# A change to a kernel

A Trainium2 kernel in raw Bass. Each change is traced through the code before it is run; then its result is given, and at the end why.

## The inputs

From the reference program:

~~~python
kernel_name = 'mk_prb_d1_jaxref_r4_5c1961'
~~~

The reference program's inputs, by name, type and shape:

~~~text
L0_attn_hidden_states: float32 [4, 1024, 256]
L0_attn_attn_norm_w: float32 [256]
L0_attn_Wq: float32 [256, 128]
L0_attn_Wk: float32 [256, 128]
L0_attn_Wv: float32 [256, 256]
L0_attn_Wg: float32 [256, 256]
L0_attn_Wgk1: float32 [256, 16]
L0_attn_Wgk2: float32 [16, 128]
L0_attn_bgk2: float32 [128]
L0_attn_gnorm_w: float32 [64]
L0_attn_Wo: float32 [256, 256]
L0_attn_mlp_norm_w: float32 [256]
L0_attn_W_gate: float32 [256, 704]
L0_attn_W_up: float32 [256, 704]
L0_attn_W_down: float32 [704, 256]
L0_ffn_norm_scale: float32 [256]
L0_ffn_w_router: float32 [8, 256]
L0_ffn_w_up: float32 [8, 1408, 256]
L0_ffn_w_down: float32 [8, 256, 704]
~~~

## The kernel

This version passes the check below. Parts that the changes do not touch are left out, as marked.

~~~python
from contextlib import ExitStack
import concourse.bass as bass
from concourse import mybir
ALU = mybir.AluOpType
ACT = mybir.ActivationFunctionType
AX = mybir.AxisListType.X
RMAX = bass.bass_isa.ReduceOp.max
F32 = mybir.dt.float32
F32R = mybir.dt.float32r
F16 = mybir.dt.float16
I32 = mybir.dt.int32
P = 128
U = 4
# ... lines 14 to 16 left out
class Tile:
    def __init__(self, h, q):
        self.h, self.q = h, q
        self.i = h * U + q
    def back(self, k):
        d = (self.q - k) // U
        return Tile(self.h + d if d else self.h, (self.q - k) % U)
def wait(eng, sem, value):
    if isinstance(value, int) and value <= 0:
        return
    eng.wait_ge(sem, value)
def rep(ap, axis, n):
    a = ap.unsqueeze(axis)
    shape = list(a.shape)
    shape[axis] = n
    return a.to_broadcast(shape)
def program(nc, x, wqk, wvg, wgk1t, wgk2, bgk2, gnw, anw, mnw, fnw, wr, wo, wup, wdn, out):
    NTOK, D = x.shape
    NT = NTOK // P
    KD = D // P
    E = wr.shape[2]
# ... lines 38 to 48 left out
    MT = (NTOK * TOPK + E * (P - 1)) // P
    TT = NT + MT
# ... lines 51 to 58 left out
    with ExitStack() as ctx:
# ... lines 60 to 62 left out
        def sem(name):
            if name not in made:
                made[name] = ctx.enter_context(nc.semaphore(name))
            return made[name]
# ... lines 67 to 74 left out
        scores = sb("scores", [P, NT, E])
        ids = sb("ids", [P, TT], I32)
        tab = sb("tab", [P, TT, 3])
        etab = sb("etab", [P, TT], I32)
# ... lines 79 to 84 left out
        ids2 = sb("ids2", [P, TT], I32)
# ... lines 86 to 136 left out
        xin = over("xin", [P, U, D])
# ... lines 138 to 187 left out
        oh1 = over("oh1", [P, NT, E])
        oh2 = over("oh2", [P, NT, E])
        ohs = over("ohs", [P, NT, E])
        sc2 = over("sc2", [P, NT, E])
        ex = over("ex", [P, NT, E])
        m1 = over("m1", [P, NT])
        m2 = over("m2", [P, NT])
# ... lines 195 to 197 left out
        em2 = over("em2", [P, NT])
# ... lines 199 to 211 left out
        NCST = 14 + 4 + NH + 7
        def part(r, first, n, p=P):
            return wall[0:p, bass.ds(r, 1), first:first + n].rearrange("p o n -> p (o n)")
        def up_ap(e, lo, k):
# ... lines 216 to 224 stand in the diff
            for q in range(U):
                step(E - 1, q, (E - 1) * U + q, E, False)
            for i in range(NT, NT + 2 * U):
                step(i // U, i % U, i)
            last = (TT - 1) // U
            with eng.Fori(E + 2, last) as h:
                for q in range(U):
                    step(h, q, (E + 2) * U + q)
            for i in range(last * U, TT + tail):
                step(i // U, i % U, i)
        block = ctx.enter_context(nc.Block())
        wsem = sem("weights_loaded")
        def phase1_done(eng):
            eng.wait_ge(sem("wo_done"), NT)
            eng.wait_ge(sem("n_ready"), NT)
            eng.wait_ge(sem("og1_ready"), NT)
            eng.wait_ge(sem("base_ready"), NT)
            for s in range(2):
                eng.wait_ge(sem(f"row_out{s}"), 16 * NT // 2)
                eng.wait_ge(sem(f"n_out{s}"), 16 * NT // 2)
# ... lines 245 to 250 stand in the diff
                (w1r[:, :, CR:CO], wr.rearrange("k p n -> p k n")),
                (w1r[:, :, CO:NC1], wo.rearrange("k p n -> p k n")),
                (gk1_sb[:], wgk1t), (gk2_sb[:], wgk2), (bgk[:], bgk2),
                (anw_sb[:], anw), (fnw_sb[:], fnw), (mnw_sb[:], mnw),
                (gnw_sb[0:dv, :], gnw), (gnw_sb[dv:2 * dv, :], gnw),
            ):
                sp.dma_start(dst, src).then_inc(wsem, 16)
            sp.dma_start(stage_u[:], wup[0].rearrange("k p n -> p k n")).then_inc(sem("stage_u_in"), 16)
            sp.dma_start(stage_d[:, 0:KH - 1, :], wdn[0, 0:(KH - 1) * P, :].rearrange("(c p) n -> p c n", p=P)).then_inc(sem("stage_d_in"), 16)
# ... lines 260 to 269 stand in the diff
                if i + 2 < NT:
                    load(t.back(-2))
                if 0 <= i - 1 < NT:
                    sp.wait_ge(sem("xr_ready"), l.i + 1)
                    sp.dma_start(rows[bass.ds(l.i * P, P), :], xr[:, l.q % 2, :]).then_inc(sem(f"row_out{l.q % 2}"), 16)
                d = l.back(4)
                if 0 <= i - 5 < NT:
                    sp.wait_ge(sem("n_ready"), d.i + 1)
                    sp.dma_start(rows[bass.ds(d.i * P + ROW2, P), :], n_sb[:, d.q % 2, :]).then_inc(sem(f"n_out{d.q % 2}"), 16)
                    sp.wait_ge(sem("base_ready"), d.i + 1)
                    sp.dma_start(out[bass.ds(d.i * P, P), :], b_sb[:, d.q % 2, :]).then_inc(sem(f"base_out{d.q % 2}"), 16)
            def dense(t, free=True):
                if free:
                    sp.wait_ge(sem("xt_done"), t.i - U + 1)
                sp.dma_start(xg[:, t.q, :], rows[bass.ds(t.i * P + ROW2, P), :]).then_inc(sem(f"x_den{t.q}"), 16)
            def weights_up(e):
                sp.wait_ge(sem("up_lo"), 2 * e)
                sp.dma_start(stage_u[:], wup[bass.ds(e, 1), :, :, :].rearrange("o k p n -> p (o k) n")).then_inc(sem("stage_u_in"), 16)
            def weights_dn(e):
# ... lines 289 to 296 stand in the diff
                for q in range(U):
                    body(h, q, 2 * U + q)
            weights_up(1)
            weights_dn(1)
            sp.wait_ge(sem("n_out0"), 16 * U // 2)
            sp.wait_ge(sem("n_out1"), 16 * U // 2)
            for q in range(U):
                dense(Tile(0, q), False)
            for i in range(NT - U, NT + 5):
                body(i // U, i % U, i)
            sp.wait_ge(sem("n_out0"), 16 * NT // 2)
            sp.wait_ge(sem("n_out1"), 16 * NT // 2)
            def group(h):
                dense(Tile(h + 1, 0))
                dense(Tile(h + 1, 1))
                weights_up(h + 2)
                dense(Tile(h + 1, 2))
                weights_dn(h + 2)
                dense(Tile(h + 1, 3))
            group(0)
            with sp.Fori(1, E - 1) as h:
                group(h)
            for q in range(U):
                sp.wait_ge(sem(f"meta_out{q}"), 16 * NT * TOPK // U)
            sp.dma_start(meta_sb[:], meta.rearrange("(j p) c -> p j c", p=P)).then_inc(sem("meta_in"), 16)
        @block.gpsimd
        def _(pool):
# ... lines 324 to 340 left out
            g.dma_start(meta.rearrange("(j p) c -> p j c", p=P), padm[:]).then_inc(sem("added"), 16)
# ... lines 342 to 368 left out
            def body(h, q, i):
                t = Tile(h, q)
                S = i < NT
                l = t.back(1)
                a, c, d = l.back(1), l.back(3), l.back(4)
                if 0 <= i - 4 < NT:
                    pool.wait_ge(sem("rh_ready"), c.i + 1)
                    wait(pool, sem("og1_ready"), c.i)
                    g.tensor_tensor(rhp[:], rh[:], half[:], ALU.pow).then_inc(sem("rhp_ready"), 1)
                if 0 <= i - 5 < NT:
                    pool.wait_ge(sem("s2e_ready"), d.i + 1)
                    wait(pool, sem("n_ready"), d.i - 1)
                    g.tensor_tensor(r2[:, d.q % 2:d.q % 2 + 1], s2e[:, d.q % 2:d.q % 2 + 1], half[:, 0:1], ALU.pow).then_inc(sem("r2_ready"), 1)
                if 0 <= i - 4 < NT:
                    pool.wait_ge(sem("og1_ready"), c.i + 1)
                    wait(pool, sem("t2_done"), c.i - 1)
                    g.tensor_tensor(og[:, c.q % 2, :], og1[:], gs[:, c.q % 2, :], ALU.mult).then_inc(sem("og_ready"), 1)
                if 0 <= i - 5 < NT:
                    pool.wait_ge(sem("x2_ready"), d.i + 1)
                    wait(pool, sem(f"base_out{(d.q + 1) % 2}"), 8 * (d.i - 1 - (d.q + 1) % 2) + 16)
                    g.tensor_tensor(b_sb[:, d.q % 2, :], x2[:, d.q % 2, :], xs[:, d.q, :], ALU.add).then_inc(sem("base_ready"), 1)
                if S:
                    pool.wait_ge(sem("ve_ready"), 2 * t.i + 2)
                    wait(pool, sem("xr_ready"), t.i - 1)
                    g.tensor_tensor(sd[:, q % 2, :], ve[:], half[:, 0:2], ALU.pow).then_inc(sem("sd_ready"), 1)
                if 0 <= i - 1 < NT:
                    pool.wait_ge(sem("xn_ready"), l.i + 1)
                    wait(pool, sem("base_ready"), l.i - U + 1)
                    g.tensor_tensor(xs[:, l.q, :], xin[:, l.q, :], xn[:, l.q, :], ALU.add).then_inc(sem("xs_ready"), 1)
                if 0 <= i - 2 < NT:
                    pool.wait_ge(sem("qe_ready"), a.i + 1)
                    wait(pool, sem("a_done"), a.i - 1)
# ... lines 401 to 407 stand in the diff
                    allreduce(1)
# ... lines 409 to 420 stand in the diff
                def scales():
                    g.tensor_copy(tabslot[:, x_.q, :], tab[:, bass.ds(x_.i, 1), :].rearrange("p o c -> p (o c)")).then_inc(sem("tab_ready"), 1)
# ... lines 423 to 428 stand in the diff
                    g.tensor_copy(idslot[:, w.q, 1:2], ids2[:, bass.ds(w.i, 1)]).then_inc(sem("sid_ready"), 1)
                if i == NT:
                    scales()
                    pool.wait_ge(sem("ids_full"), 2)
                if NT <= i < TT:
                    wait(pool, sem("xt_done"), t.i - 3)
                    g.tensor_copy(idslot[:, q, 0:1], ids[:, bass.ds(t.i, 1)]).then_inc(sem("id_ready"), 1)
                places = [(t.back(U), q)] * (U <= i < NT) + [(t, U + q)] * (NT - U <= i < NT)
                if i == U:
                    pool.wait_ge(sem("slots_ready"), 2)
                for m_, r in places:
                    if r == q:
                        wait(pool, sem(f"meta_out{q}"), (h - 1) * 16 * TOPK)
                    for k in range(TOPK):
                        g.tensor_copy(ptok[:, r, k, :], pairs[:, bass.ds(m_.i, 1), k, :].rearrange("p o c -> p (o c)")).then_inc(sem("pt_ready"), 1)
                        g.tensor_copy(pslot[:, r, k:k + 1], slot_i[:, bass.ds(m_.i, 1), k]).then_inc(sem("pt_ready"), 1)
                if places:
                    pool.wait_ge(sem("pt_ready"), (t.i - U + 1 + (i - NT + U + 1) * (len(places) == 2)) * 2 * TOPK)
                if add:
                    pool.wait_ge(sem("sid_ready"), w.i + 1)
                if NT <= i < TT:
                    pool.wait_ge(sem("id_ready"), t.i - NT + 1)
                if 0 <= i - 2 < TT and i != NT:
                    scales()
                if NT <= i < TT:
                    g.indirect_dma_start(out=xg[:, q, :], out_offset=None, in_=rows,
                                         in_offset=bass.IndirectOffsetOnAxis(ap=idslot[:, q, 0:1], axis=0)).then_inc(sem(f"x_gat{q}"), 16)
                if add:
                    g.indirect_dma_start(out=out, out_offset=bass.IndirectOffsetOnAxis(ap=idslot[:, w.q, 1:2], axis=0),
                                         in_=yo[:, w.q, :], in_offset=None, bounds_check=NTOK - 1, oob_is_err=False,
                                         compute_op=ALU.add).then_inc(sem("added"), 16)
                for m_, r in places:
                    for k in range(TOPK):
                        g.indirect_dma_start(out=meta, out_offset=bass.IndirectOffsetOnAxis(ap=pslot[:, r, k:k + 1], axis=0),
                                             in_=ptok[:, r, k, :], in_offset=None).then_inc(sem(f"meta_out{q}"), 16)
                if e is not None and q in (1, 2):
                    n = q - 1
                    pool.wait_ge(sem("pr_up" if n == 0 else "pr_dn"), e + 1)
# ... lines 467 to 473 stand in the diff
            s = nc.scalar
            act.preload_act_table_set("natural_log_exp_and_others")
            for k in range(KD):
# ... lines 477 to 484 left out
            def body(h, q, i):
                t = Tile(h, q)
# ... lines 487 to 495 left out
                if 0 <= i - 5 < NT:
                    act.wait_ge(sem("x2_ready"), d.i + 1)
                    s.activation(sq2[:], x2[:, dp, :], ACT.Square, accum_out=s2[:, dp:dp + 1]).then_inc(sem("s2_ready"), 1)
                if A:
# ... lines 500 to 502 left out
                    s.activation(e1[:], au[:], ACT.Exp, scale=-1.0).then_inc(sem("e1_ready"), 1)
# ... lines 504 to 519 left out
                if A:
                    wait(act, sem("lg_ready"), a.i)
                    s.activation(eg[:], bank[2][:, DV:2 * DV], ACT.Exp, scale=-1.0).then_inc(sem("eg_ready"), 1)
# ... lines 523 to 525 left out
                if A:
                    act.wait_ge(sem("bs_ready"), a.i + 1)
                    wait(act, sem("st_steps"), 5 * (a.i - 1))
                    s.activation(eb[:, ap, :], bs[:], ACT.Exp, scale=GSCALE).then_inc(sem("eb_ready"), 1)
                    wait(act, sem("ke_ready"), a.i)
                    s.activation(enb[:], bs[:], ACT.Exp, scale=-GSCALE).then_inc(sem("enb_ready"), 1)
# ... lines 532 to 538 left out
                    s.activation(n_sb[:, dp, :], x2[:, dp, :], ACT.Copy, scale=r2[:, dp:dp + 1]).then_inc(sem("n_ready"), 1)
                if A:
                    act.wait_ge(sem("lg_ready"), a.i + 1)
                    wait(act, sem("gs_ready"), a.i)
# ... lines 543 to 562 stand in the diff
                if 0 <= i - 2 < TT:
                    act.wait_ge(sem("ht_done"), d.i + 1)
                    wait(act, sem("dn_done"), d.i)
                    s.activation(hT_h[:, 0:4, :].rearrange("p c n -> p (c n)"), bank[5][:], ACT.Copy).then_inc(sem("hth_ready"), 1)
                    s.activation(hT_h[:, 4, :], bank[6][:, 0:P], ACT.Copy).then_inc(sem("hth_ready"), 1)
                    s.activation(hT_h[0:HT, 5, :], bank[6][0:HT, P:2 * P], ACT.Copy).then_inc(sem("hth_ready"), 1)
                if 0 <= i - 3 < TT:
                    act.wait_ge(sem("dn_done"), y.i + 1)
                    wait(act, sem("added"), 16 * (y.i - 2))
                    s.activation(yo[:, y.q, :], bank[7][:, 0:D], ACT.Copy, scale=tabslot[:, y.q, 2:3]).then_inc(sem("y_ready"), 1)
                if i < TT:
                    act.wait_ge(sem("xt_done"), t.i + 1)
                    wait(act, sem("up_done"), 3 * (t.i - 1))
                    s.activation(xT_h[:, q % 2].rearrange("p k n -> p (k n)"), bank[0][:, 0:D], ACT.Copy, scale=XS).then_inc(sem("xth_ready"), 1)
                if 0 <= i - 1 < TT:
                    act.wait_ge(sem("tab_ready"), u.i + 1)
                    for n, (o, w) in enumerate(SL):
                        act.wait_ge(sem("up_done"), 3 * u.i + n + 1)
# ... lines 581 to 593 stand in the diff
            v = nc.vector
            dve.wait_ge(wsem, 16 * 12)
            dve.wait_ge(sem("gk_done"), 2)
            for k in range(KD):
# ... lines 598 to 606 left out
            for k in range(KD):
                dve.wait_ge(sem("w1_hi"), k + 1)
                v.tensor_tensor(w1l[:, k, :], w1r[:, k, :], w1h[:, k, :].bitcast(F32), ALU.subtract).then_inc(sem("w1_lo"), 1)
            dve.wait_ge(sem("cst"), NCST)
            def amax_up(e, n):
                dve.wait_ge(sem("stage_u_in"), (e + 1) * 16)
                v.tensor_reduce(pm[:], stage_u[:], AX, ALU.max, apply_absolute_value=True).then_inc(sem("pm_steps"), 1)
                dve.wait_ge(sem("pm_steps"), 2 * e + 1)
                v.tensor_tensor(pmn[:], pm[:], nabs[:, n, :], ALU.mult).then_inc(sem("pm_steps"), 1)
                dve.wait_ge(sem("pm_steps"), 2 * e + 2)
                v.tensor_reduce(pr[:, 0:1], pmn[:], AX, ALU.max).then_inc(sem("pr_up"), 1)
# ... lines 618 to 620 left out
            def scale_up(e, nw):
# ... lines 622 to 626 left out
                v.tensor_scalar(ext[:, 0, bass.ds(e, 1)], amg[:, 0:1], 1.0 / (WS * XS), None, ALU.mult).then_inc(n, 1)
                dve.wait_ge(n, 3 * e + 3)
                v.tensor_scalar(fu[:], nw[:], ia[:, 0:1], WS, ALU.mult, ALU.mult).then_inc(sem("fu_ready"), 1)
                v.tensor_scalar(ext[:, 1, bass.ds(e, 1)], ia[:, 0:1], 0.5 / (WS * XS), None, ALU.mult).then_inc(sem("kap_ready"), 1)
            def scale_dn(e):
# ... lines 632 to 639 left out
                v.tensor_scalar(ext[:, 2, bass.ds(e, 1)], am2[:], amg[:, 1:2], 2.0 / WS, ALU.mult, ALU.mult).then_inc(n, 1)
            def lo_up(e, k):
                dve.wait_ge(sem("up_hi"), 2 * e + k + 1)
                v.scalar_tensor_tensor(up_ap(e, 1, k), stage_u[:, k, :], fu[:, k:k + 1], up_ap(e, 0, k), ALU.mult, ALU.subtract).then_inc(sem("up_lo"), 1)
            def lo_dn(e):
                dve.wait_ge(sem("dn_hi"), e + 1)
                v.scalar_tensor_tensor(dn_ap(e, 1), stage_d[:].rearrange("p c n -> p (c n)"), fd[:], dn_ap(e, 0), ALU.mult, ALU.subtract).then_inc(sem("dn_lo"), 1)
            def body(h, q, i):
                t = Tile(h, q)
# ... lines 649 to 653 left out
                if C:
                    dve.wait_ge(sem("sq_ready"), c.i + 1)
                    v.tensor_reduce(ss[:], sq[:].rearrange("p (h e) -> p h e", h=NH), AX, ALU.add).then_inc(sem("ss_ready"), 1)
                    dve.wait_ge(sem("ss_ready"), c.i + 1)
                    wait(dve, sem("rhp_ready"), c.i)
                    v.tensor_scalar(rh[:], ss[:], 1.0 / dv, 1e-6, ALU.mult, ALU.add).then_inc(sem("rh_ready"), 1)
                if 0 <= i - 1 < NT:
# ... lines 661 to 663 left out
                    v.tensor_scalar(xr[:, lp, :], xin[:, l.q, :], mv[:, lp, 0:1], sd[:, lp, 1:2], ALU.subtract, ALU.mult).then_inc(sem("xr_ready"), 1)
                if 0 <= i - 5 < NT:
# ... lines 666 to 668 left out
                    v.tensor_tensor(x2[:, dp, :], bank[7][:, 0:D], xn[:, d.q, :], ALU.add).then_inc(sem("x2_ready"), 1)
                if 0 <= i - 1 < NT:
                    wait(dve, sem("x2_ready"), l.i - U + 1)
                    wait(dve, sem("xs_ready"), l.i - U + 1)
                    v.tensor_scalar(xn[:, l.q, :], xin[:, l.q, :], mv[:, lp, 0:1], sd[:, lp, 0:1], ALU.subtract, ALU.mult).then_inc(sem("xn_ready"), 1)
                if B:
                    dve.wait_ge(sem("sig_ready"), b.i + 1)
                    wait(dve, sem("og_ready"), b.i - 1)
                    v.tensor_tensor(gs[:, bp, :], bank[2][:, DV:2 * DV], sig[:], ALU.mult).then_inc(sem("gs_ready"), 1)
                if C:
                    dve.wait_ge(sem("rhp_ready"), c.i + 1)
                    wait(dve, sem("og_ready"), c.i)
                    v.tensor_tensor(og1[:].rearrange("p (h e) -> p h e", h=NH), bank[5][:, 0:DV].rearrange("p (h e) -> p h e", h=NH),
                                    rep(rhp[:], 2, dv), ALU.mult).then_inc(sem("og1_ready"), 1)
                if 0 <= i - 5 < NT:
                    dve.wait_ge(sem("s2_ready"), d.i + 1)
                    wait(dve, sem("r2_ready"), d.i - 1)
                    v.tensor_scalar(s2e[:, dp:dp + 1], s2[:, dp:dp + 1], 1.0 / D, 1e-6, ALU.mult, ALU.add).then_inc(sem("s2e_ready"), 1)
                if S:
                    k = sem("ln_steps")
                    dve.wait_ge(sem(f"x_in{q}"), 16 * h + 16)
                    v.bn_stats(st[:], xin[:, q, :]).then_inc(k, 1)
                    dve.wait_ge(k, 2 * t.i + 1)
                if B:
# ... lines 693 to 695 left out
                    v.scalar_tensor_tensor(sbd[:, 0], rep(tst[:], 1, NH), fac[:], rep(hmask[:], 2, dv), ALU.mult, ALU.mult).then_inc(n, 1)
                if S:
                    v.bn_aggr(mv[:, q % 2, :], st[:]).then_inc(k, 1)
                if B:
                    dve.wait_ge(sem("a_done"), b.i + 1)
                    wait(dve, sem("o_done"), b.i)
                    v.tensor_tensor(at[:], bank[3][:].rearrange("p (h n) -> p h n", h=NH), rep(cmask[:], 1, NH), ALU.mult).then_inc(sem("at_ready"), 1)
                    dve.wait_ge(sem("m_done"), b.i + 1)
                    dve.wait_ge(n, 5 * b.i + 1)
                    v.scalar_tensor_tensor(tst[:], tst[:], fac[:], bank[4][:, 0:dv], ALU.mult, ALU.add).then_inc(n, 1)
                if B:
                    dve.wait_ge(n, 5 * b.i + 2)
                    v.scalar_tensor_tensor(sbd[:, 1], rep(tst[:], 1, NH), eb[:, bp, CH - 1:CH], rep(hmask[:], 2, dv), ALU.mult, ALU.mult).then_inc(n, 1)
                if S:
                    dve.wait_ge(k, 2 * t.i + 2)
                    wait(dve, sem("sd_ready"), t.i)
                    v.tensor_scalar(ve[:, 0:1], mv[:, q % 2, 1:2], 1e-5, None, ALU.add).then_inc(sem("ve_ready"), 1)
                    v.tensor_scalar(ve[:, 1:2], mv[:, q % 2, 1:2], 1.0 + 1e-6, 1e-11, ALU.mult, ALU.add).then_inc(sem("ve_ready"), 1)
                if A:
                    dve.wait_ge(sem("qk_done"), a.i + 1)
                    dve.wait_ge(sem("au_ready"), a.i + 1)
                    v.tensor_scalar(mu[:], bank[1][:, 0:P], bgk[:], 0.0, ALU.add, ALU.min).then_inc(sem("mu_ready"), 1)
                    v.tensor_copy(scores[:, bass.ds(a.i, 1), :].rearrange("p o e -> p (o e)"), bank[1][:, 3 * P:3 * P + E]).then_inc(sem("sc_ready"), 1)
                if B:
                    dve.wait_ge(n, 5 * b.i + 3)
                    v.scalar_tensor_tensor(tst[:], tst[:], eb[:, bp, CH - 1:CH], bank[4][:, dv:2 * dv], ALU.mult, ALU.add).then_inc(n, 1)
                    v.tensor_tensor(fac[:], eb[:, bp, P - 1:P], keep[:, bass.ds(b.i + 1, 1)], ALU.mult).then_inc(n, 1)
                if A:
                    dve.wait_ge(sem("le_ready"), a.i + 1)
                    dve.wait_ge(sem("mu_ready"), a.i + 1)
                    v.tensor_tensor(gl[:], mu[:], le[:], ALU.subtract).then_inc(sem("gl_ready"), 1)
                    dve.wait_ge(sem("gl_ready"), a.i + 1)
                    wait(dve, sem("enb_ready"), a.i)
                    v.tensor_tensor_scan(bs[:], smask[:], gl[:], 0.0, ALU.mult, ALU.add).then_inc(sem("bs_ready"), 1)
                if C:
                    dve.wait_ge(sem("oh_ready"), c.i + 1)
                    v.tensor_tensor(ol_[:].rearrange("p k n -> p (k n)"), bank[6][:, 0:D],
                                    oh_[:].rearrange("p k n -> p (k n)").bitcast(F32), ALU.subtract).then_inc(sem("ol_ready"), 1)
                if 0 <= i - 1 < NT:
                    dve.wait_ge(sem("xh_ready"), l.i + 1)
                    v.tensor_tensor(xl[:, lp].rearrange("p k n -> p (k n)"), bank[0][:, 0:D],
                                    xh[:, lp].rearrange("p k n -> p (k n)").bitcast(F32), ALU.subtract).then_inc(sem("xl_ready"), 1)
                if A:
                    dve.wait_ge(sem("eb_ready"), a.i + 1)
                    wait(dve, sem("qbd_ready"), a.i - 1)
                    wait(dve, sem("o_done"), a.i - 1)
                    v.scalar_tensor_tensor(qe[:, ap, :], bank[1][:, P:2 * P], QSCALE, eb[:, ap, :], ALU.mult, ALU.mult).then_inc(sem("qe_ready"), 1)
                    dve.wait_ge(sem("enb_ready"), a.i + 1)
                    wait(dve, sem("kt_done"), a.i - 1)
# ... lines 745 to 760 stand in the diff
                    body(h, q, 2 * U + q)
            dve.wait_ge(sem("kap_ready"), 1)
            dve.wait_ge(sem("sd_steps"), 4)
            for n in range(3):
                v.tensor_scalar(tab[:, 0:NT, n], ones[:, 0:NT], ext[:, n, 0:1], None, ALU.mult).then_inc(sem("tab_dense"), 1)
            rs = [0]
            def link(ins):
                rs[0] += 1
                ins.then_inc(sem("rt_steps"), 1)
                dve.wait_ge(sem("rt_steps"), rs[0])
            def pick(src, m, oh):
                link(v.tensor_reduce(m[:], src[:], AX, ALU.max))
                link(v.tensor_tensor(eqm[:], src[:], rep(m[:], 2, E), ALU.is_equal))
                link(v.scalar_tensor_tensor(key[:], eqm[:], float(-E), rep(iota_e8[:], 1, NT), ALU.mult, ALU.add))
                link(v.tensor_reduce(ix[:], key[:], AX, ALU.min))
                link(v.tensor_tensor(oh[:], rep(ix[:], 2, E), rep(iota_e[:], 1, NT), ALU.is_equal))
            def places():
                link(v.tensor_copy(tot[:], bank[4][:, 256:512].rearrange("p (t e) -> p e t", e=E)))
                link(v.tensor_tensor_scan(inc[:].rearrange("p e t -> p (e t)"), zm[:].rearrange("p e t -> p (e t)"),
                                          tot[:].rearrange("p e t -> p (e t)"), 0.0, ALU.mult, ALU.add))
                link(v.tensor_scalar(pad[:], inc[:, :, NT - 1], float(P - 1), None, ALU.add))
                link(v.tensor_copy(rem[:], pad[:]))
                link(v.tensor_scalar(rem[:], rem[:], 7, 7, ALU.logical_shift_right, ALU.logical_shift_left))
                link(v.tensor_copy(pad[:], rem[:]))
                link(v.tensor_tensor_scan(end[:], ones[:, 0:E], pad[:], 0.0, ALU.mult, ALU.add))
                link(v.tensor_tensor(start[:], end[:], pad[:], ALU.subtract))
                link(v.tensor_tensor(inc[:], inc[:], tot[:], ALU.subtract))
                link(v.tensor_tensor(inc[:], inc[:], rep(start[:], 2, NT), ALU.add))
            def slots():
                link(v.tensor_tensor(key[:], bank[4][:, 0:256].rearrange("p (t e) -> p t e", e=E), inc[:].rearrange("p e t -> p t e"), ALU.add))
                for k, o in enumerate((oh1, oh2)):
                    link(v.tensor_tensor(eqm[:], key[:], o[:], ALU.mult))
                    link(v.tensor_reduce(slf[:, :, k], eqm[:], AX, ALU.add))
                v.tensor_copy(slot_i[:], slf[:]).then_inc(sem("slots_ready"), 1)
            def probabilities():
                dve.wait_ge(sem("ex_ready"), 2)
                link(v.tensor_reduce(den[:], ex[:], AX, ALU.add))
                link(v.reciprocal(rden[:], den[:]))
                v.tensor_copy(pairs[:, :, 0, 1].bitcast(F32), rden[:]).then_inc(sem("pair_ready"), 1)
                dve.wait_ge(sem("pair_ready"), 1)
                v.tensor_tensor(pairs[:, :, 1, 1].bitcast(F32), em2[:], rden[:], ALU.mult).then_inc(sem("slots_ready"), 1)
            def regions():
                link(v.tensor_tensor(cmp[:], rep(iota_j[:], 2, E), rep(end[:], 1, MT), ALU.is_ge))
                link(v.tensor_reduce(rj[:], cmp[:], AX, ALU.add))
# ... lines 805 to 823 stand in the diff
                if 0 <= i - 2 < TT:
                    for n, (c0, c1, rr_, b_) in enumerate(((0, 4, P, 5), (4, 5, P, 6), (5, 6, HT, 6))):
                        dve.wait_ge(sem("hth_ready"), 3 * d.i + 3)
                        f = 0 if b_ == 5 else (c0 - 4) * P
                        v.tensor_tensor(hT_l[0:rr_, c0:c1, :].rearrange("p c n -> p (c n)"), bank[b_][0:rr_, f:f + (c1 - c0) * P],
                                        hT_h[0:rr_, c0:c1, :].rearrange("p c n -> p (c n)"), ALU.subtract).then_inc(sem("htl_ready"), 1)
                if i < TT:
# ... lines 831 to 837 stand in the diff
                        scale_up(e, fnw_sb)
                    if q == 1:
                        scale_dn(e)
                        lo_up(e, 0)
                    if q == 2:
                        lo_dn(e)
                if 0 <= i - 1 < TT:
# ... lines 845 to 849 left out
                if e is not None:
                    if q == 0:
                        amax_dn(e)
                    if q == 1:
# ... lines 854 to 865 stand in the diff
                    dve.wait_ge(sem("etab_ready"), 2)
                    dve.wait_ge(sem("meta_in"), 16)
                    v.tensor_copy(ids[:, NT:TT], meta_sb[:, :, 0]).then_inc(sem("ids_full"), 1)
                    v.tensor_copy(ids2[:, NT:TT], meta_sb[:, :, 0]).then_inc(sem("ids_full"), 1)
                    dve.wait_ge(sem("up_lo"), 2 * R)
# ... lines 871 to 873 left out
                    for n in range(3):
                        link(v.tensor_tensor(prod, oneh[:], rep(ext[:, n, 1:R], 1, MT), ALU.mult))
                        if n < 2:
                            v.tensor_reduce(tab[:, NT:TT, n], prod, AX, ALU.add).then_inc(sem("tab_full"), 1)
                            dve.wait_ge(sem("tab_full"), n + 1)
# ... lines 879 to 884 stand in the diff
            m = nc.tensor
            def three(outp, hi, lo, whi, wlo, first, last):
                m.matmul(outp, hi, whi, start=first, stop=False, skip_group_check=True)
                m.matmul(outp, hi, wlo, start=False, stop=False, skip_group_check=True)
# ... lines 889 to 894 left out
            def body(h, q, i):
                t = Tile(h, q)
# ... lines 897 to 900 left out
                if B:
                    pe.wait_ge(sem("ke_ready"), b.i + 1)
                    wait(pe, sem("st_steps"), 5 * b.i)
                    m.transpose(bank[4][:, P:2 * P], ke[:, bp, :], ident[:]).then_inc(sem("kt_done"), 1)
                if A:
                    pe.wait_ge(sem("xl_ready"), a.i + 1)
                    wait(pe, sem("ke_ready"), a.i)
                    wait(pe, sem("sc_ready"), a.i)
# ... lines 909 to 915 left out
                if B:
                    pe.wait_ge(sem("qbd_ready"), b.i + 1)
                    wait(pe, sem("at_ready"), b.i)
# ... lines 919 to 926 left out
                if 0 <= i - 1 < NT:
                    pe.wait_ge(sem("xr_ready"), l.i + 1)
                    wait(pe, sem("xl_ready"), l.i)
# ... lines 930 to 932 left out
                if A:
                    wait(pe, sem("v_ready"), a.i)
                    wait(pe, sem("gs_ready"), a.i)
# ... lines 936 to 938 left out
                if C:
                    pe.wait_ge(sem("og_ready"), c.i + 1)
                    wait(pe, sem("ol_ready"), c.i)
# ... lines 942 to 944 left out
                if B:
                    pe.wait_ge(sem("st_steps"), 5 * b.i + 3)
                    pe.wait_ge(sem("at_ready"), b.i + 1)
                    wait(pe, sem("og1_ready"), b.i)
# ... lines 949 to 955 left out
                if C:
                    pe.wait_ge(sem("ol_ready"), c.i + 1)
                    wait(pe, sem("x2_ready"), c.i)
                    for k in range(KD):
                        ins = three(bank[7][:, 0:D], oh_[:, k, :], ol_[:, k, :], w1h[:, k, CO:NC1], w1l[:, k, CO:NC1], k == 0, k == KD - 1)
                    ins.then_inc(sem("wo_done"), 1)
            for i in range(2 * U):
                body(i // U, i % U, i)
# ... lines 964 to 976 stand in the diff
                if i == NT + 1:
# ... lines 978 to 983 stand in the diff
                    rd = pe.value_load(etab[0:1, bass.ds(d.i, 1)], min_val=0, max_val=R - 1)
                if 0 <= i - 2 < TT:
                    pe.wait_ge(sem("h_ready"), 3 * d.i + 3)
# ... lines 987 to 989 left out
                        ins = m.transpose(bank[5 + c // 4][0:w, (c % 4) * P:(c % 4 + 1) * P], hid[:, c * P:c * P + w], ident[:])
                    ins.then_inc(sem("ht_done"), 1)
                if i == 1:
# ... lines 993 to 1000 stand in the diff
                    for k in range(KD):
                        ins = m.transpose(bank[0][:, k * P:(k + 1) * P], xg[:, q, k * P:(k + 1) * P], ident[:])
                    ins.then_inc(sem("xt_done"), 1)
                if 0 <= i - 1 < TT:
                    pe.wait_ge(sem("xtl_ready"), u.i + 1)
                    for n, (o, w) in enumerate(SL):
                        wait(pe, sem("h_ready"), 3 * (u.i - 1) + n + 1)
                        for k in range(KD):
                            xhi, xlo = xT_h[:, u.q % 2, k, :], xT_l[:, u.q % 2, k, :]
                            ins = three(bank[1 + n][:, 0:2 * w], xhi, xlo, part(ru, UPH + k * NUP + 2 * o, 2 * w), part(ru, UPL + k * NUP + 2 * o, 2 * w),
# ... lines 1011 to 1016 stand in the diff
                        w = P if c < KH - 1 else HT
# ... lines 1018 to 1023 stand in the diff
    import concourse.bacc as _bacc
    from concourse.bass_utils import run_bass_kernel_spmd as _run
    a = {k[3:]: np.asarray(v) for k, v in inputs.items()}
    x = a["attn_hidden_states"]
    B, T, D = x.shape
# ... lines 1029 to 1056 left out
~~~

## The check

Each version is built for the chip and then run in the instruction-level simulator with its race detector on. The run must end, and the outputs must be finite and agree with the reference within bounds. A version can fail by a data race, a semaphore race, a deadlock, NaN or inf, wrong values, a read of memory that it has not written, or a refusal by the build. The simulator fills memory that was never written with NaN and refuses most reads of bytes that still belong to an earlier tile.

## Change 1, to the kernel above

~~~diff
--- before.py
+++ after.py
@@ -216,9 +216,11 @@
             return part(e, (UPH, UPL)[lo] + k * NUP, NUP)
         def dn_ap(e, lo):
             return part(e, (DNH, DNL)[lo], KH * D)
-        def run2(eng, step, tail=3):
-            for i in range(2 * U):
-                step(i // U, i % U, i, i // U + 1)
+        def dense(step, i):
+            step(i // U, i % U, i, i // U + 1)
+        def run2(eng, step, first=3, tail=3):
+            for i in range(first, 2 * U):
+                dense(step, i)
             with eng.Fori(2, E - 1) as h:
                 for q in range(U):
                     step(h, q, 2 * U + q, h + 1)
@@ -245,6 +247,12 @@
                 eng.wait_ge(sem(f"base_out{s}"), 16 * NT // 2)
         @block.sync
         def _(sp):
+            def load(t):
+                wait(sp, sem("xs_ready"), t.i - U + 1)
+                wait(sp, sem("xr_ready"), t.i - U + 1)
+                sp.dma_start(xin[:, t.q, :], x[bass.ds(t.i * P, P), :]).then_inc(sem(f"x_in{t.q}"), 16)
+            load(Tile(0, 0))
+            load(Tile(0, 1))
             for dst, src in (
                 (w1r[:, :, CQ:CV], wqk.rearrange("k p n -> p k n")),
                 (w1r[:, :, CV:CR], wvg.rearrange("k p n -> p k n")),
@@ -260,10 +268,6 @@
             sp.dma_start(stage_d[0:HT, KH - 1, :], wdn[0, (KH - 1) * P:HID, :]).then_inc(sem("stage_d_in"), 16)
             sp.wait_ge(sem("fill_ready"), 1)
             sp.dma_start(rows[NTOK:NTOK + P, :], zrow[:]).then_inc(sem("fill_out"), 16)
-            def load(t):
-                wait(sp, sem("xs_ready"), t.i - U + 1)
-                wait(sp, sem("xr_ready"), t.i - U + 1)
-                sp.dma_start(xin[:, t.q, :], x[bass.ds(t.i * P, P), :]).then_inc(sem(f"x_in{t.q}"), 16)
             def body(h, q, i):
                 t = Tile(h, q)
                 l = t.back(1)
@@ -289,8 +293,6 @@
                 sp.wait_ge(sem("dn_lo"), e)
                 sp.dma_start(stage_d[:, 0:KH - 1, :], wdn[bass.ds(e, 1), 0:(KH - 1) * P, :].rearrange("o (c p) n -> p (o c) n", p=P)).then_inc(sem("stage_d_in"), 16)
                 sp.dma_start(stage_d[0:HT, KH - 1, :], wdn[bass.ds(e, 1), (KH - 1) * P:HID, :].rearrange("o p n -> (o p) n")).then_inc(sem("stage_d_in"), 16)
-            load(Tile(0, 0))
-            load(Tile(0, 1))
             for i in range(2 * U):
                 body(i // U, i % U, i)
             with sp.Fori(2, NT // U - 1) as h:
@@ -401,7 +403,7 @@
                     g.tensor_tensor(qbd[:, a.q % 2, :, :], rep(qe[:, a.q % 2, :], 1, NH), rep(hmask[:], 2, P), ALU.mult).then_inc(sem("qbd_ready"), 1)
             for i in range(2 * U):
                 body(i // U, i % U, i)
-                if i == 1:
+                if i == 2:
                     pool.wait_ge(sem("pr_up"), 1)
                     allreduce(0)
                     pool.wait_ge(sem("pr_dn"), 1)
@@ -409,12 +411,6 @@
             with pool.Fori(2, NT // U) as h:
                 for q in range(U):
                     body(h, q, 2 * U + q)
-            for i in range(NT, NT + 5):
-                body(i // U, i % U, i)
-            phase1_done(pool)
-            pool.wait_ge(sem("fill_out"), 16)
-            pool.wait_ge(sem("added"), 16)
-            pool.wait_ge(sem("tab_dense"), 3)
             def step(h, q, i, e=None, more=True):
                 t = Tile(h, q)
                 x_, w = t.back(2), t.back(6)
@@ -423,6 +419,10 @@
                 if i == NT + 2:
                     pool.wait_ge(sem("tab_full"), 3)
                 add = 0 <= i - 6 < TT
+                if i == 6:
+                    phase1_done(pool)
+                    pool.wait_ge(sem("fill_out"), 16)
+                    pool.wait_ge(sem("added"), 16)
                 if add:
                     pool.wait_ge(sem("y_ready"), w.i + 1)
                     wait(pool, sem("added"), w.i * 16 + 16)
@@ -467,7 +467,13 @@
                     wait(pool, sem("pr_copied"), 2 * (e - 1) + n)
                     g.tensor_tensor(prc[:, n:n + 1], pr[:, n:n + 1], ones[:, 0:1], ALU.mult).then_inc(sem("pr_copied"), 1)
                     allreduce(n)
-            run2(pool, step, 6)
+            for i in range(NT, NT + 5):
+                body(i // U, i % U, i)
+                if i == NT + 2:
+                    pool.wait_ge(sem("tab_dense"), 3)
+                    for k in range(3):
+                        dense(step, k)
+            run2(pool, step, tail=6)
             pool.wait_ge(sem("added"), 16 * TT + 16)
         @block.scalar
         def _(act):
@@ -543,20 +549,14 @@
                     s.activation(sig[:], gs1[:], ACT.Exp, scale=-1.0).then_inc(sem("sig_ready"), 1)
             for i in range(2 * U):
                 body(i // U, i % U, i)
-                if i == 1:
+                if i == 3:
                     hi_up(0, 0)
                     hi_up(0, 1)
-                if i == 2:
+                if i == 4:
                     hi_dn(0)
             with act.Fori(2, NT // U) as h:
                 for q in range(U):
                     body(h, q, 2 * U + q)
-            for i in range(NT, NT + 5):
-                body(i // U, i % U, i)
-            act.wait_ge(sem("rt_ex"), 1)
-            s.activation(ex[:].rearrange("p t e -> p (t e)"), sc2[:].rearrange("p t e -> p (t e)"), ACT.Exp).then_inc(sem("ex_ready"), 1)
-            act.wait_ge(sem("rt_em2"), 1)
-            s.activation(em2[:], m2[:], ACT.Exp).then_inc(sem("ex_ready"), 1)
             def step(h, q, i, e=None, more=True):
                 t = Tile(h, q)
                 u, d, y = t.back(1), t.back(2), t.back(3)
@@ -581,13 +581,25 @@
                         wait(act, sem("h_ready"), 3 * (u.i - 1) + n + 1)
                         s.activation(sg[:, o:o + w], bank[1 + n][:, 0:w], ACT.Silu, scale=tabslot[:, u.q, 0:1]).then_inc(sem("sg_ready"), 1)
                 if e is not None:
-                    if i == 0:
+                    if i == U:
                         phase1_done(act)
                     if q == 0:
                         hi_up(e, 0)
                         hi_up(e, 1)
                     if q == 1:
                         hi_dn(e)
+            for i in range(NT, NT + 5):
+                body(i // U, i % U, i)
+                if i == NT + 2:
+                    dense(step, 0)
+                    act.wait_ge(sem("rt_ex"), 1)
+                    s.activation(ex[:].rearrange("p t e -> p (t e)"), sc2[:].rearrange("p t e -> p (t e)"), ACT.Exp).then_inc(sem("ex_ready"), 1)
+                    act.wait_ge(sem("rt_em2"), 1)
+                    s.activation(em2[:], m2[:], ACT.Exp).then_inc(sem("ex_ready"), 1)
+                if i == NT + 3:
+                    dense(step, 1)
+                if i == NT + 4:
+                    dense(step, 2)
             run2(act, step)
         @block.vector
         def _(dve):
@@ -745,16 +757,18 @@
                     v.tensor_tensor(ke[:, ap, :], bank[1][:, 2 * P:3 * P], enb[:], ALU.mult).then_inc(sem("ke_ready"), 1)
             for i in range(2 * U):
                 body(i // U, i % U, i)
-                if i == 0:
+                if i == 1:
                     amax_up(0, 0)
+                if i == 2:
                     amax_dn(0)
-                if i == 1:
+                if i == 3:
                     scale_up(0, mnw_sb)
                     scale_dn(0)
-                if i == 2:
+                if i == 4:
                     lo_up(0, 0)
+                if i == 5:
                     lo_up(0, 1)
-                if i == 3:
+                if i == 6:
                     lo_dn(0)
             with dve.Fori(2, NT // U) as h:
                 for q in range(U):
@@ -805,19 +819,6 @@
                 link(v.tensor_scalar(rj[:], rj[:], float(E - 1), 1.0, ALU.min, ALU.add))
                 v.tensor_copy(etab[:, NT:TT], rj[:]).then_inc(sem("etab_ready"), 1)
                 v.tensor_tensor(oneh[:], rep(rj[:], 2, E), rep(iota_r[:], 1, MT), ALU.is_equal).then_inc(sem("etab_ready"), 1)
-            for i in range(NT, NT + 5):
-                body(i // U, i % U, i)
-                if i == NT + 1:
-                    dve.wait_ge(sem("sc_ready"), NT)
-                    pick(scores, m1, oh1)
-                if i == NT + 2:
-                    link(v.scalar_tensor_tensor(sc2[:], oh1[:], -3.0e38, scores[:], ALU.mult, ALU.add))
-                    pick(sc2, m2, oh2)
-                if i == NT + 3:
-                    link(v.tensor_tensor(ohs[:], oh1[:], oh2[:], ALU.add))
-                    v.tensor_tensor(sc2[:], scores[:], rep(m1[:], 2, E), ALU.subtract).then_inc(sem("rt_ex"), 1)
-                    v.tensor_tensor(m2[:], m2[:], m1[:], ALU.subtract).then_inc(sem("rt_em2"), 1)
-                    amax_up(1, 1)
             def step(h, q, i, e=None, more=True):
                 t = Tile(h, q)
                 u, d, y = t.back(1), t.back(2), t.back(3)
@@ -831,7 +832,7 @@
                     dve.wait_ge(sem("xth_ready"), t.i + 1)
                     v.scalar_tensor_tensor(xT_l[:, q % 2].rearrange("p k n -> p (k n)"), bank[0][:, 0:D], XS,
                                            xT_h[:, q % 2].rearrange("p k n -> p (k n)"), ALU.mult, ALU.subtract).then_inc(sem("xtl_ready"), 1)
-                if i == 1:
+                if i == U + 1:
                     phase1_done(dve)
                 if e is not None:
                     if q == 0:
@@ -854,12 +855,12 @@
                         lo_up(e, 1)
                     if q == 3 and more:
                         amax_up(e + 1, 1)
-                if i == 0:
+                if i == 1:
                     dve.wait_ge(sem("px_done"), 1)
                     places()
-                if i == 1:
+                if i == 2:
                     slots()
-                if i == 2:
+                if i == 3:
                     probabilities()
                     regions()
                 if i == NT - 1:
@@ -879,6 +880,23 @@
                         else:
                             link(v.tensor_reduce(ysc[:], prod, AX, ALU.add))
                             v.tensor_tensor(tab[:, NT:TT, 2], ysc[:], meta_sb[:, :, 1].bitcast(F32), ALU.mult).then_inc(sem("tab_full"), 1)
+            for i in range(NT, NT + 5):
+                body(i // U, i % U, i)
+                if i == NT + 1:
+                    amax_up(1, 1)
+                    dve.wait_ge(sem("sc_ready"), NT)
+                    pick(scores, m1, oh1)
+                if i == NT + 2:
+                    link(v.scalar_tensor_tensor(sc2[:], oh1[:], -3.0e38, scores[:], ALU.mult, ALU.add))
+                    pick(sc2, m2, oh2)
+                    link(v.tensor_tensor(ohs[:], oh1[:], oh2[:], ALU.add))
+                    v.tensor_tensor(sc2[:], scores[:], rep(m1[:], 2, E), ALU.subtract).then_inc(sem("rt_ex"), 1)
+                    v.tensor_tensor(m2[:], m2[:], m1[:], ALU.subtract).then_inc(sem("rt_em2"), 1)
+                    dense(step, 0)
+                if i == NT + 3:
+                    dense(step, 1)
+                if i == NT + 4:
+                    dense(step, 2)
             run2(dve, step)
         @block.tensor
         def _(pe):
@@ -964,13 +982,6 @@
             with pe.Fori(2, NT // U) as h:
                 for q in range(U):
                     body(h, q, 2 * U + q)
-            for i in range(NT, NT + 5):
-                body(i // U, i % U, i)
-            pe.wait_ge(sem("ke_ready"), NT)
-            pe.wait_ge(sem("gs_ready"), NT)
-            pe.wait_ge(sem("og1_ready"), NT)
-            pe.wait_ge(sem("up_lo"), 2)
-            pe.wait_ge(sem("dn_lo"), 1)
             def step(h, q, i, e=None, more=True):
                 t = Tile(h, q)
                 u, d = t.back(1), t.back(2)
@@ -978,6 +989,17 @@
                     pe.wait_ge(sem("up_lo"), 2 * R)
                     pe.wait_ge(sem("dn_lo"), R)
                     pe.wait_ge(sem("etab_ready"), 1)
+                if i == 0:
+                    pe.wait_ge(sem("xl_ready"), NT)
+                if i == 1:
+                    pe.wait_ge(sem("ke_ready"), NT)
+                    pe.wait_ge(sem("gs_ready"), NT)
+                    pe.wait_ge(sem("at_ready"), NT)
+                    pe.wait_ge(sem("up_lo"), 2)
+                if i == 2:
+                    pe.wait_ge(sem("og1_ready"), NT)
+                    pe.wait_ge(sem("ol_ready"), NT)
+                    pe.wait_ge(sem("dn_lo"), 1)
                 if 0 <= i - 1 < TT:
                     ru = pe.value_load(etab[0:1, bass.ds(u.i, 1)], min_val=0, max_val=R - 1)
                 if 0 <= i - 2 < TT:
@@ -993,8 +1015,6 @@
                     pe.wait_ge(sem("rt_ex"), 1)
                     m.matmul(bank[4][:, 0:256], tri[:], ohs[:].rearrange("p t e -> p (t e)"), start=True, stop=True)
                     m.matmul(bank[4][:, 256:512], ones[:], ohs[:].rearrange("p t e -> p (t e)"), start=True, stop=True).then_inc(sem("px_done"), 1)
-                if i == 2:
-                    pe.wait_ge(sem("x2_ready"), NT)
                 if i < TT:
                     pe.wait_ge(sem(f"x_den{q}" if i < NT else f"x_gat{q}"), 16 * (h if i < NT else h - E) + 16)
                     wait(pe, sem("xtl_ready"), t.i)
@@ -1011,6 +1031,8 @@
                                         k == 0, k == KD - 1)
                         ins.then_inc(sem("up_done"), 1)
                 if 0 <= i - 2 < TT:
+                    if i == 2:
+                        pe.wait_ge(sem("x2_ready"), NT)
                     pe.wait_ge(sem("htl_ready"), 3 * d.i + 3)
                     wait(pe, sem("y_ready"), d.i)
                     for c in range(KH):
@@ -1018,6 +1040,10 @@
                         ins = three(bank[7][:, 0:D], hT_h[0:w, c, :], hT_l[0:w, c, :], part(rd, DNH + c * D, D, w), part(rd, DNL + c * D, D, w),
                                     c == 0, c == KH - 1)
                     ins.then_inc(sem("dn_done"), 1)
+            for i in range(NT, NT + 5):
+                body(i // U, i % U, i)
+                if i >= NT + 2:
+                    dense(step, i - NT - 2)
             run2(pe, step)
 def kernel(**inputs):
     import numpy as np
~~~

### Trace

1. Hunks in order.
 - `run2` gains `first=3`, and `dense(step, i)` calls a step with e = i//U+1.
 - SP: `load` and tiles 0 and 1 move ahead of the weight DMAs (xin, x_in0, x_in1).
 - Pool: the first `allreduce` pair moves from i == 1 to i == 2. The block `phase1_done`, `fill_out`, `added` moves from before all steps to step i == 6. Steps 0..2 run after body NT+2.
 - ACT: hi_up(0)/hi_dn(0) move to bodies 3 and 4. Steps 0, 1, 2 follow bodies NT+2, NT+3, NT+4. `phase1_done` goes to i == U.
 - DVE: weight-0 work is spread over bodies 1..6. `amax_up(1, 1)` moves to NT+1 and rt_ex to NT+2. Steps 0..2 are interleaved, `phase1_done` moves to U+1, and places/slots/probabilities move one step later.
 - PE: waits are split over steps 0, 1, 2 (banks 0 to 7), and `x2_ready` sits before the down matmul.

2. Early loads. The first loads wait on 0-3 and 1-3 values, so `wait` returns at once. The only destination is xin slots 0 and 1. Each x_in semaphore still gets 16 per load in the same order, and `bn_stats` waits `16 * h + 16`. This closes.

3. Phase-1 weight pipeline: does a cycle appear?
 - Pool after body 2 waits pr_up 1 (DVE after body 1) and pr_dn 1 (DVE after body 2).
 - DVE's scale_up(0) after body 3 needs those reductions. DVE body 3 needs sd_ready for tile 2, which pool body 2 gives; C starts at i = 4, so no rhp of pool body 3 is needed.
 - ACT's hi_up(0) after body 3 needs fu from DVE after body 3; DVE's lo_up(0,0) after body 4 needs up_hi 1; lo_dn after 6 needs dn_hi 1 from ACT after 4.
 Every edge points back, so there is no cycle.

4. Tail deadlock, traced with NT = E*U = 32.
 - DVE at NT+2 finishes its body, raises rt_ex, and enters step 0. It waits xth_ready 1, which comes from ACT step 0 through xt_done 1 from PE step 0. PE step 0 needs xl_ready NT (DVE body NT) and x_den0, which SP issues before its tail loop.
 - DVE step 0 then calls scale_up(1), needing pool's allreduce(0) in step 1. Pool reaches that after body NT+2 and tab_dense 3, and pr_up 2 is met by `amax_up(1, 1)` at NT+1.
 - Pool step 2 needs pr_dn 2 from amax_dn(1) in DVE step 0. Pool body NT+3 then supplies rhp to DVE body NT+3.
 - ACT step 0's hi_up(1) needs fu from DVE step 0. ACT step 1 needs tab_ready 1 from pool step 2, already issued.
 - PE step 1 needs gs and at at NT (DVE body NT+2), xtl 1 and rt_ex. DVE step 1's places() needs px_done from PE step 1.
 The order is acyclic.

5. PSUM in the interleave.
 - Bank 0: its last phase-1 reader is xl at NT, and xl waits for xh; `xl_ready` NT closes it.
 - Banks 1 to 3: ke, gs and at at NT come before the up matmuls of step 1.
 - Bank 4: px waits rt_ex, which DVE raises after the linked pick operations that follow body NT+2's last tst read; VectorE is a strict FIFO by the Trainium skill.
 - Banks 5 and 6: og1 and ol at NT precede the transposes of step 2. The sq read of bank 5 precedes og1 through ss, rh and rhp.
 - Bank 7: x2_ready NT stands directly before `three(bank[7]...)`.
 - PE bodies after step 0 use no bank 0, and body NT+4 has no A, B or C matmul left.
 Closed.

6. Wall slot 1. ACT now writes hi parts of e = 1 before `phase1_done`, as DVE does lo parts. Do the `over` buffers lie in slot 1? The layout lines are left out. One indication: in the earlier kernel hi_up(1) in ACT step 0 wrote slot 1 before `slots()` read oh1 and oh2 in DVE step 1 (the `lo_up` calls ahead of it wait for `up_hi`), so those routing buffers cannot lie there. For xin and its kin the printed lines do not decide, so nothing is charged. For e = 2, `i == U` on ACT and `U + 1` on DVE restore the wait, and scale_up(2) follows DVE step 3, where routing ends.

7. The moved pool block: which accesses did its waits protect?
 - `phase1_done` protects `out`: `add` starts at i = 6, and the block sits before `if add`. Closed.
 - `fill_out` protects the zero rows of `rows`, read by gathers from i = NT = 32. Closed.
 - `added >= 16` marks completion of `g.dma_start(meta..., padm[:]).then_inc(sem("added"), 16)`, which writes all of `meta`. Which later instruction first writes meta?

8. Following meta. `places = [(t.back(U), q)] * (U <= i < NT)` is non-empty from i = 4. At i = 4 pool waits slots_ready 2, and meta_out0 with value (1-1)*16*TOPK = 0, so nothing. It copies ptok and pslot, waits pt_ready, and issues TOPK `g.indirect_dma_start(out=meta, ...)`. At i = 5 it does the same with q = 1. Only at i = 6 does `pool.wait_ge(sem("added"), 16)` run. So the scatters of i = 4 and 5 hit meta before any printed wait on the pad fill.

9. Does something else order them? Other waits on `added`: ACT's `wait(act, sem("added"), 16 * (y.i - 2))` is positive only from y = 3, at step 6. The `w.i * 16 + 16` wait on pool is also at i = 6. slots_ready comes from DVE's slots and probabilities, whose chain (px, scores, ex) never touches the fill. tab_dense and pr_* do not either. Both transfers leave the Pool queue, but the Trainium skill (DMA: Bandwidth & Descriptors) says two DMAs through the same engine or queue are not ordered and that the completion semaphore is the only ordering. The scatters and the pad fill write the same DRAM rows, so this is an unordered write after write. Before the change, the wait preceded every step.

10. Could values show it? The fill is issued at kernel start and the scatters come after the whole of phase 1, so in time the fill lands long before; the data would likely be right. The ordering, however, is missing on every schedule, and a race detector judges that.

11. Weighing. Deadlock and PSUM places close by explicit waits; slot 1 stays undecided on left-out lines and would also be a race. The forecast is a data race on `meta` between the pad fill and the scatters of steps 4 and 5; the doubt is whether the detector counts two DMAs of one queue as ordered.

Verdict before the run: it fails with a data race (chance of passing: 38 in 100).

### Result

The version deadlocked.

~~~text
DeadlockException: Deadlock detected!
simulate(): machine quiescent with 10 timeline(s) still parked — deadlock:
  Core 0: PL waits for DVE, DVE waits for ACT, ACT waits for PL.
  The program has branches, so an instruction said to be still to come may never run.
  Core 0: PL is stuck at I-919 (TensorCopy, kernel.py:443): slots_ready (Sem155) is 1 and must be >= 2. DVE I-4381 (TensorTensor, kernel.py:815) would add 1, but comes 12 instructions after I-4360, where DVE is stuck.
  Core 0: DVE is stuck at I-4360 (EventSemaphore, just before kernel.py:849): sg_ready (Sem205) is 6 and must be >= 7. ACT I-2415 (Activation, kernel.py:582) would add 1, but comes 1 instruction after I-2414, where ACT is stuck; 86 more instructions would add to it.
  Core 0: ACT is stuck at I-2414 (EventSemaphore, just before kernel.py:582): tab_ready (Sem154) is 2 and must be >= 3. PL I-924 (TensorCopy, kernel.py:418) would add 1, but comes 4 instructions after I-919, where PL is stuck; 28 more instructions would add to it.
  Core 0: SP is stuck at I-13137 (FusedRegOps, just before kernel.py:288): xt_done (Sem125) is 4 and must be >= 5. PE I-6740 (Matmult, kernel.py:1022) would add 1, but comes 9 instructi
~~~

## Trying a fix

The message shows a three-engine ring. Pool step 4 waits for `slots_ready` 2, whose second increment is `probabilities()` at the end of DVE step 3. Change 1 moved that call there from step 2. DVE step 3 first needs `sg_ready` 3*2+1 = 7, from ACT step 3, which needs `tab_ready` 3. Pool issues that in step 4, in the `scales()` call behind the `slots_ready` wait. The message is cut inside the SP entry. A repair must issue tile 2's scale copy before the wait. At `i == NT` the kernel already hoists `scales()` this way, and doing so at `i == U` keeps the later routing. Behind the ring lies the fault of trace steps 8 and 9: the scatters of steps 4 and 5 precede the `added` 16 wait at step 6. That block must stand at `i == U`.

~~~diff
--- before.py
+++ after.py
@@ -420,5 +420,5 @@
                     pool.wait_ge(sem("tab_full"), 3)
                 add = 0 <= i - 6 < TT
-                if i == 6:
+                if i == U:
                     phase1_done(pool)
                     pool.wait_ge(sem("fill_out"), 16)
@@ -436,4 +436,5 @@
                 places = [(t.back(U), q)] * (U <= i < NT) + [(t, U + q)] * (NT - U <= i < NT)
                 if i == U:
+                    scales()
                     pool.wait_ge(sem("slots_ready"), 2)
                 for m_, r in places:
@@ -449,5 +450,5 @@
                 if NT <= i < TT:
                     pool.wait_ge(sem("id_ready"), t.i - NT + 1)
-                if 0 <= i - 2 < TT and i != NT:
+                if 0 <= i - 2 < TT and i not in (U, NT):
                     scales()
                 if NT <= i < TT:
~~~

Each step still issues one scale copy, and tile 2's is the first use of its slot, so `tab_ready` 3 arrives and the ring opens. The block at step 4 waits only for phase-1 work that all engines issue before their step 3 and for the fills, so it adds no ring and covers both early scatters. What remains is a race the deadlock hid, such as an overlay in left-out lines touched before `phase1_done`. Chance of passing: 80 in 100.

The patched version passed the check.

The pass confirms that the ring is gone and that no check failed afterwards; the patched version was not run on a chip. No run isolated the `added` hunk. "That block must stand at `i == U`" is too strong: by the printed lines only its `added` wait guards the scatters, and `phase1_done` and `fill_out` could stay at step 6. Moving them too makes Pool wait earlier than the printed accesses need. "A repair must issue tile 2's scale copy before the wait" is too strong as well: calling `probabilities()` at the end of DVE step 2, where it stood before the change, would also put its increment ahead of the `sg_ready` 7 wait. "Each step still issues one scale copy" is false of steps 0 and 1 and of the steps from `TT + 2` on, since `0 <= i - 2 < TT` holds only from step 2 to step `TT + 1`.

## Why change 1 failed

The rule comes from the code and the message: an increment later in an engine's program cannot meet a wait that stands before it. Before the change `probabilities()` ran in DVE step 2, which needs only tile 1's scales, and Pool issues those in step 3, ahead of its routing wait. A chip would hang too: each engine runs its own stream in order, synchronised only by semaphores.

The trace in hindsight. Step 4 went wrong. It walked the interleaved steps 0 to 2 and closed with "The order is acyclic", never advancing to DVE step 3 or Pool step 4, although step 1 had recorded that probabilities moved one step later. Steps 8 and 9 named the wait and its source, but neither asked what DVE step 3 needs first.

The printed code gave nearly all of the answer. The omitted DVE lines hold the `sg_ready` wait, but the tile pipeline already suggests it.

The missing `added` wait of steps 7 to 9 is sound as a reading of the printed code; Pool lines between the fill and the bodies are left out. No scatter was reached in the failing run, so no run showed that race; in the patched version the wait stands ahead of the scatters. Step 11 repeated the false close of step 4 in "Deadlock and PSUM places close by explicit waits", and so ranked the race above a stop that occurs on every schedule before it.

To carry over. When a producer moves later in its engine's program, list every wait that now stands before it and did not before, and follow each to the engine that waits on the moved semaphore, checking whether that engine issues the needed increment before or after its own wait.
